# A change to a kernel

A Trainium2 kernel in raw Bass. Each change is traced through the code before it is run; then its result is given, and at the end why.

## The inputs

From the reference program:

~~~python
kernel_name = 'mk_early_fusion_d1_tok_img512_r4_4524a9'
~~~

The reference program's inputs, by name, type and shape:

~~~text
x: float32 [64, 3, 96, 96]
txt: float32 [64, 128, 128]
L0_tok_W_main: float32 [64, 768]
L0_tok_b_main: float32 [64]
L0_tok_W_sx: float32 [16, 768]
L0_tok_b_sx: float32 [16]
L0_tok_W_sy: float32 [16, 768]
L0_tok_b_sy: float32 [16]
L0_tok_ln_g: float32 [128]
L0_tok_ln_b: float32 [128]
L0_attn_Wqkv: float32 [384, 128]
L0_attn_bqkv: float32 [384]
L0_attn_Wproj: float32 [128, 128]
L0_attn_bproj: float32 [128]
L0_ffn_ln1_g: float32 [128]
L0_ffn_ln1_b: float32 [128]
L0_ffn_wq: float32 [128, 128]
L0_ffn_wk: float32 [128, 128]
L0_ffn_wv: float32 [128, 128]
L0_ffn_wo: float32 [128, 128]
L0_ffn_ln2_g: float32 [128]
L0_ffn_ln2_b: float32 [128]
L0_ffn_wr: float32 [128, 64]
L0_ffn_w1: float32 [64, 128, 512]
L0_ffn_b1: float32 [64, 512]
L0_ffn_w2: float32 [64, 512, 128]
L0_ffn_b2: float32 [64, 128]
~~~

## The kernel

This version passes the check below. Parts that the changes do not touch are left out, as marked.

~~~python
from contextlib import ExitStack
import concourse.bass as bass
from concourse import mybir
F32 = mybir.dt.float32
U32 = mybir.dt.uint32
BF16 = mybir.dt.bfloat16
ALU = mybir.AluOpType
ACT = mybir.ActivationFunctionType
AX = mybir.AxisListType
B = 64
NP = 6
IMG = 36
TXT = 128
N = IMG + TXT
H = 128
# ... lines 16 to 18 left out
E = 64
# ... lines 20 to 23 left out
CHOICES = B * N * 2
SCALE = HD ** -0.5
EPS = 1e-5
GRP = 16
# ... lines 28 to 33 left out
BLOCKS_MAX = (E + (CHOICES - 1) // 128 + 3) // 4 * 4
RING = 4
WRING = 8
BIG = 65536.0
BUFS = 4
SPLIT = HALF // 16 * 16
PARTS = ((0, SPLIT), (SPLIT, HALF))
def program(nc, x, txt, w_tok, b_tok, ln_g, ln_b, moves, ident_d, tri, rope, w_qk0, b_qk0, w_v0, b_v0,
            w_o0, w_qk1, one_row, w_v1, w_o1, g1, be1, g2, be2, w_r, w1, b1, w2, b2, out):
    with ExitStack() as ctx:
        def sb(name, shape, dt=F32):
            return ctx.enter_context(nc.sbuf_tensor(name, shape, dt))
        def sem(name):
            return ctx.enter_context(nc.semaphore(name))
        tokens = nc.dram_tensor("tokens", [B, IMG, H], F32).ap()
        slots_x = nc.dram_tensor("slots_x", [SLOTS + 128, ROW], F32).ap()
        scratch = nc.dram_tensor("scratch", [8, E], F32).ap()
        choice_y = nc.dram_tensor("choice_y", [CHOICES, H], F32).ap()
        ps = ctx.enter_context(nc.psum_tensor("ps", [128, 8, 512], F32))
        ident = sb("ident", [128, 128])
        trif = sb("trif", [HALF, HALF])
        trib = sb("trib", [HALF, HALF], BF16)
        allb = sb("allb", [HALF, HALF], BF16)
        movem = sb("movem", [128, 4, 128])
        wtok = sb("wtok", [128, 6, 128])
        btok = sb("btok", [128, 1])
        lng = sb("lng", [2 * IMG, H])
        lnb = sb("lnb", [2 * IMG, H])
        ropet = sb("ropet", [128, 8, N])
        bqk0 = sb("bqk0", [128, 8])
        ropeb = sb("ropeb", [128, 4, N])
        wqk0 = sb("wqk0", [128, 8, 128])
        wv0 = sb("wv0", [128, 128])
        bv0 = sb("bv0", [HALF, H])
        wo0 = sb("wo0", [128, 2, H])
        wqk1 = sb("wqk1", [128, 4, 128])
        onerow = sb("onerow", [128, 1])
        wv1 = sb("wv1", [128, 128])
        wo1 = sb("wo1", [128, 2, H])
        g1c = sb("g1c", [128, 1])
        be1c = sb("be1c", [128, 1])
        g2r = sb("g2r", [HALF, H])
        be2r = sb("be2r", [HALF, H])
        wr = sb("wr", [128, E])
        iota = sb("iota", [HALF, E])
        zeros = sb("zeros", [128, 2 * ROW])
        mhalf = sb("mhalf", [128, 8])
        b1c = sb("b1c", [128, E, FC])
        def two(name, shape, dt=F32):
            return [sb(f"{name}{p}", shape, dt) for p in range(2)]
        hin = two("hin", [HALF, 2, H])
        h1 = two("h1", [HALF, 2, H])
        xin = two("xin", [HALF, 2, H])
        xm = two("xm", [HALF, 2, H])
        xh = two("xh", [HALF, 2, H])
        xh2 = two("xh2", [HALF, 2, H])
        x2 = two("x2", [HALF, 2, 2, ROW])
        ln = range(3)
        stat = [two(f"stat{l}", [HALF, 2, 6]) for l in ln]
        mv = [two(f"mv{l}", [HALF, 2, 2]) for l in ln]
        ve = [two(f"ve{l}", [HALF, 2, 2]) for l in ln]
        rs = [two(f"rs{l}", [HALF, 2, 2]) for l in ln]
        xhT = two("xhT", [128, N])
        x2T = two("x2T", [128, N])
        wide = sb("wide", [128, 9344])
        rt = [wide[:, i * 8 * N:(i + 1) * 8 * N].rearrange("p (g n) -> p g n", g=8) for i in range(2)]
        qk = two("qk", [128, 4, N])
        qkb = two("qkb", [128, 4, N], BF16)
        keys = [wide[:, (i + 2) * 8 * N:(i + 3) * 8 * N].rearrange("p (j g n) -> p j g n", j=4, g=2) for i in range(2)]
        spare = wide[:, 32 * N:32 * N + 32 * H]
        qm = two("qm", [128, 2, N])
        mx = two("mx", [HALF, 2, NH * 32])
        va = two("va", [HALF, 2, NH, 32])
        big = two("big", [128, FC * CAP])
        pT = [b[0:HALF, :].rearrange("p (s h n) -> p s h n", s=2, h=NH) for b in big]
        cut = lambda b, o, n: big[b][:, o:o + n]
        ex = [cut(0, i * ROW, ROW) for i in range(RING)]
        eT = [cut(0, 516 + i * 128, 128) for i in range(2)]
        hT = [cut(0, 772 + i * F, F).rearrange("p (f c) -> p f c", f=FC) for i in range(2)]
        wring = wide[:, 0:2 * WRING * F].rearrange("p (b w) -> p b w", b=WRING)
        w1c = [wide[:, (2 * WRING + i) * F:(2 * WRING + i + 1) * F] for i in range(2)]
        count64 = cut(0, 772, BLOCKS_MAX)
        ended = cut(0, 772 + BLOCKS_MAX, BLOCKS_MAX)
# ... lines 117 to 124 stand in the diff
        oT = two("oT", [128, 2, N])
        lg = two("lg", [HALF, 2, E])
        v8 = two("v8", [HALF, 2, 8])
        i8 = two("i8", [HALF, 2, 8], U32)
        dif = sb("dif", [HALF, 2 * B])
        ix = two("ix", [HALF, 2, 2])
        oh = two("oh", [HALF, 2, 2, E], BF16)
        ohs = two("ohs", [HALF, 2, E], BF16)
        before = two("before", [HALF, 2, E])
        taken = two("taken", [HALF, E])
        sel = two("sel", [HALF, 2, 2, E])
        pos = two("pos", [HALF, 2, 2])
        mnp = two("mnp", [HALF, 2, 2])
        slf = two("slf", [HALF, 2, 2])
        scu = two("scu", [HALF, 2, 2], U32)
        off = two("off", [HALF, 2, 2])
        store = sb("store", [128, 2 * B * H])
        resid = store[0:HALF, :].rearrange("p (t c) -> p t c", c=H)
        gate = sb("gate", [HALF, 2 * B * 2])
        weight = [t[:, :, :].rearrange("p t e -> p (t e)") for t in before]
        def early(o, shape):
            n = shape[1] * (shape[2] if len(shape) > 2 else 1) * (shape[3] if len(shape) > 3 else 1)
            flat_part = spare[0:shape[0], o:o + n]
            if len(shape) == 2:
                return flat_part
            if len(shape) == 3:
                return flat_part.rearrange("p (a b) -> p a b", a=shape[1])
            return flat_part.rearrange("p (a b c) -> p a b c", a=shape[1], b=shape[2])
        xs = [store[0:ROWS, i * 4608:(i + 1) * 4608].rearrange("p (c y w) -> p c y w", c=3, y=16) for i in range(2)]
        xr = store[0:ROWS, 2 * 4608:3 * 4608].rearrange("p (j f) -> p j f", j=NP)
        xT = [wide[:, 8 * N + i * 576:8 * N + (i + 1) * 576].rearrange("p (g c) -> p g c", g=2) for i in range(2)]
        tokT = early(0, [128, 2, 288])
        gpad = early(576, [128, GRP, 8, 8])
        tok = early(1600, [2 * IMG, 8, H])
        tok2 = early(2624, [2 * IMG, 8, H])
        tstat = early(3648, [2 * IMG, 8, 6])
        tmv = early(3696, [2 * IMG, 8, 2])
        tve = early(3712, [2 * IMG, 8])
        trs = early(3720, [2 * IMG, 8])
        eu = [sb(f"eu{p}", [128, 1], U32) for p in range(RING)]
        number = [sb(f"number{p}", [128, 1]) for p in range(RING)]
        own = sb("own", [E, 2 * E])
        nblk = sb("nblk", [E, 4])
        ringw = sb("ringw", [E, 2])
        end_u = sb("end_u", [1, E], U32)
        flat = [b[0:HALF, :] for b in big] + [spare[0:HALF, p * 16 * H:(p + 1) * 16 * H] for p in range(2)]
        yl = [f[:, 0:8 * H].rearrange("p (t k c) -> p t k c", t=4, k=2) for f in flat]
        fin = [f[:, 8 * H:12 * H].rearrange("p (t c) -> p t c", t=4) for f in flat]
        tmpd = [f[:, 12 * H:16 * H].rearrange("p (t c) -> p t c", t=4) for f in flat]
        patch_consts_in = sem("patch_consts_in")
        consts_in = sem("consts_in")
        xs_in = [sem(f"xs_in{i}") for i in range(2)]
        memset_done = sem("memset_done")
        iota_done = sem("iota_done")
        tables_step = sem("tables_step")
        slots_zeroed = sem("slots_zeroed")
        choices_zeroed = sem("choices_zeroed")
        patch_rows = sem("patch_rows")
        patch_ps = sem("patch_ps")
        patch_sb = sem("patch_sb")
        emb_ps = sem("emb_ps")
        emb_sb = sem("emb_sb")
        tokT_ps = sem("tokT_ps")
        tokT_sb = sem("tokT_sb")
        tok_ps = sem("tok_ps")
        tok_sb = sem("tok_sb")
        tok_stat = sem("tok_stat")
        tok_step = sem("tok_step")
        tok_norm = sem("tok_norm")
        tok_out = sem("tok_out")
        waits_passed = sem("waits_passed")
        def sems(name):
            return [sem(f"{name}{p}") for p in range(2)]
        hin_in = sems("hin_in")
        stat_step = [sems(f"stat_step_{l}") for l in ln]
        ve_ready = [sems(f"ve_ready_{l}") for l in ln]
        rs_ready = [sems(f"rs_ready_{l}") for l in ln]
        xh_ready = sems("xh_ready")
        xin_ready = sems("xin_ready")
        xh2_step = sems("xh2_step")
# ... lines 205 to 230 left out
        lg_ready = sems("lg_ready")
        top_step = sems("top_step")
        idx_ready = sems("idx_ready")
        ohs_ready = sems("ohs_ready")
        weight_step = sem("weight_step")
        cnt_ps = sems("cnt_ps")
        taken_ready = sem("taken_ready")
        cnt_read = sems("cnt_read")
        slot_step = sems("slot_step")
        scu_ready = sems("scu_ready")
        gate_done = sem("gate_done")
        scat_out = sems("scat_out")
        weights_in = [sem(f"weights_in{p}") for p in range(4)]
        weights_ready = sem("weights_ready")
        rows_in = [sem(f"rows_in{p}") for p in range(RING)]
        number_done = sem("number_done")
        number_used = sem("number_used")
        table_step = sem("table_step")
        table_ps = sem("table_ps")
        eT_ps = sem("eT_ps")
        eT_ready = sem("eT_ready")
        h_ps = sem("h_ps")
        gelu_done = sem("gelu_done")
        ey_ps = sem("ey_ps")
        ey_ready = sem("ey_ready")
        ey_out = [sem(f"ey_out{p}") for p in range(RING)]
        yl_in = [sem(f"yl_in{p}") for p in range(BUFS)]
        fin_step = sem("fin_step")
        fin_ready = sem("fin_ready")
        fin_out = [sem(f"fin_out{p}") for p in range(BUFS)]
        patch_consts = [
            (ident[:, :], ident_d), (movem[:, :, :], moves.rearrange("s p n -> p s n")),
            (wtok[:, :, :], w_tok.rearrange("(k p) n -> p k n", p=128)), (btok[:, :], b_tok),
            (lng[:, :], ln_g.broadcast_to([2 * IMG, H])), (lnb[:, :], ln_b.broadcast_to([2 * IMG, H])),
        ]
        consts = [
            (trif[:, :], tri), (ropet[:, :, :], rope), (bqk0[:, :], b_qk0),
            (wqk0[:, :, :], w_qk0), (wv0[:, :], w_v0), (bv0[:, :], b_v0.broadcast_to([HALF, H])), (wo0[:, :, :], w_o0),
            (wqk1[:, :, :], w_qk1), (onerow[:, :], one_row), (wv1[:, :], w_v1),
            (wo1[:, :, :], w_o1), (g1c[:, :], g1), (be1c[:, :], be1), (g2r[:, :], g2.broadcast_to([HALF, H])),
            (be2r[:, :], be2.broadcast_to([HALF, H])), (wr[:, :], w_r), (b1c[:, :, :], b1),
        ]
        def c1(n):
            return n + 1
        def c2(n, a):
            return n * 2 + (a + 1)
        def c4(n, a, s):
            return n * 4 + (2 * a + s + 1)
        def c8(n, a, s, half):
            return n * 8 + (4 * a + 2 * s + half + 1)
        def n2(it, p):
            return it * 2 + (p + 1)
        def settled(eng):
            eng.sem_inc(waits_passed, 1)
        R = [ps[:, 4 * p:4 * p + 4, :] for p in range(2)]
        def bank(p, b, rows, c0, c1):
            return ps[0:rows, 4 * p + b, c0:c1]
        def schedule(eng, half, tail):
            last = B // 2 - 1
            def pair(n, more=True):
                half((1, 0, n), (0, 0, n))
                half((0, 1, n), (1, 0, n))
                half((1, 1, n), (0, 1, n))
                half((0, 0, n + 1), (1, 1, n), more)
            half((0, 0, 0), None)
            pair(0)
            with eng.Fori(1, last) as n:
                pair(n)
            pair(last, False)
            tail(last)
        def patch_order(eng, patches, tokens_of):
            last = B // GRP // 2 - 1
            patches(0, 0)
            with eng.Fori(0, last) as m:
                patches(m, 1)
                tokens_of(m, 0)
                patches(m + 1, 0)
                tokens_of(m, 1)
            patches(last, 1)
            tokens_of(last, 0, False)
# ... lines 311 to 321 stand in the diff
            with eng.Fori(0, last) as m:
# ... lines 323 to 329 stand in the diff
            second_part(last, 2, look[2])
            second_part(last, 3, look[3])
        def entries(eng, table, n, largest):
            return nc.values_load_multi_w_load_instructions(
                table[:, bass.ds(n, RING)], [eng.engine], min_val=0, max_val=largest,
                skip_runtime_bounds_check_because="the table is clamped on the chip")[1]
        def first(n):
            return isinstance(n, int) and n == 0
        block = ctx.enter_context(nc.Block())
        @block.sync
        def _(sp):
            for s in fin_out:
                sp.sem_inc(s, 32)
            for dst, src in patch_consts:
                sp.dma_start(dst, src).then_inc(patch_consts_in, 16)
            def load_patches(m, i):
                for b in range(GRP):
                    sp.dma_start(xs[i][b * NP:(b + 1) * NP, :, :, :],
                                 x[bass.ds((m * 2 + i) * GRP + b, 1)].rearrange("b c (i y) w -> (b i) c y w", y=16)
                                 ).then_inc(xs_in[i], 16)
            for i in range(2):
                load_patches(0, i)
            for dst, src in consts:
                sp.dma_start(dst, src).then_inc(consts_in, 16)
            with sp.Fori(0, B // GRP // 2 - 1) as m:
                for i in range(2):
                    sp.wait_ge(patch_rows, n2(m, i) + 1)
                    load_patches(m + 1, i)
            def load_image(p, image):
                sp.dma_start(hin[p][0:IMG, 0, :], tokens[image, :, :].rearrange("o n c -> (o n) c")).then_inc(hin_in[p], 16)
                sp.dma_start(hin[p][IMG:HALF, 0, :], txt[image, 0:HALF - IMG, :].rearrange("o n c -> (o n) c")
                             ).then_inc(hin_in[p], 16)
                sp.dma_start(hin[p][:, 1, :], txt[image, HALF - IMG:TXT, :].rearrange("o n c -> (o n) c")
                             ).then_inc(hin_in[p], 16)
            sp.wait_ge(tok_out, 16 + 16)
            for p in range(2):
                load_image(p, bass.ds(p, 1))
            sp.wait_ge(tok_out, 16 * 4 + 16)
            with sp.Fori(0, B // 2 - 1) as n:
                for p in range(2):
                    sp.wait_ge(h_ready[p], c2(n, 0))
                    load_image(p, bass.ds(n * 2 + (2 + p), 1))
            for p in range(2):
                sp.wait_ge(h_ready[p], c2(B // 2 - 1, 1))
            def load_weights(m, b):
                e = bass.ds(m * WRING + b, 1)
                done = weights_in[b % 4]
                sp.dma_start(wring[:, b, 0:F], w1[e, :, :].rearrange("o h f -> (o h) f")).then_inc(done, 16)
                sp.dma_start(wring[:, b, F:2 * F].rearrange("p (f h) -> p f h", h=H),
                             w2[e, :, :].rearrange("o (q c) h -> (o q) c h", c=FC)).then_inc(done, 16)
                sp.dma_start(b2r[:, b, :], b2[e, :].broadcast_to([128, H])).then_inc(done, 16)
            def landed(m, b):
                sp.wait_ge(weights_in[b % 4], m * 96 + 48 * (b // 4 + 1))
                sp.sem_inc(weights_ready, 1)
            for b in range(WRING):
                load_weights(0, b)
                if b >= 3:
                    landed(0, b - 3)
            sp.wait_ge(table_step, 13)
            with sp.Fori(0, E // WRING - 1) as m:
                for b in range(WRING):
                    done = sp.value_load(end_u[0:1, bass.ds(m * WRING + b, 1)], min_val=3, max_val=BLOCKS_MAX + 2)
                    sp.wait_ge(ey_ready, done)
                    settled(sp)
                    load_weights(m + 1, b)
                    if b >= 3:
                        landed(m + 1, b - 3)
                    else:
                        landed(m, b + WRING - 3)
            for b in range(WRING - 3, WRING):
                landed(E // WRING - 1, b)
            with sp.Fori(0, B // 8) as it:
                for p in range(BUFS):
                    sp.wait_ge(fin_ready, it * BUFS + (p + 1 + BUFS))
                    o = out.rearrange("b (t q) c -> q (b t) c", t=2)
                    for q0, q1 in PARTS:
                        sp.dma_start(o[q0:q1, bass.ds(it * 16 + 4 * p, 4), :], fin[p][q0:q1, :, :]).then_inc(fin_out[p], 16)
            for p in range(BUFS):
                sp.wait_ge(fin_out[p], 32 * (B // 8) + 32)
        @block.tensor
        def _(pe):
# ... lines 411 to 520 left out
            def idle_products(p, count):
                for _ in range(count):
# ... lines 523 to 620 left out
            def block_tables():
                pe.wait_ge(table_step, 6)
                pe.matmul(ps[0:E, 6, 0:1], own[:, E:2 * E], nblk[:, 2:3], start=True, stop=True)
                pe.matmul(ps[0:1, 6, E:2 * E], nblk[:, 2:3], own[:, E:2 * E], start=True, stop=True).then_inc(table_ps, 1)
                pe.wait_ge(table_step, 8)
                pe.matmul(ps[0:1, 6, 0:BLOCKS_MAX], ringw[:, 0:1], ended[0:E, :], start=True, stop=True)
                pe.matmul(ps[0:1, 6, BLOCKS_MAX:2 * BLOCKS_MAX], ringw[:, 1:2], ended[0:E, :], start=True, stop=True)
                pe.matmul(ps[0:1, 7, 0:BLOCKS_MAX], nblk[:, 2:3], ended[0:E, :], start=True, stop=True).then_inc(table_ps, 1)
                pe.wait_ge(table_step, 13)
            block_tables()
            def turn_slots(m, p, look):
# ... lines 632 to 634 left out
            def first_product(m, p, look):
# ... lines 636 to 640 left out
            def second_product(m, p, b):
                pe.wait_ge(ey_ready, m * 4 + p + 1)
                for f in range(FC):
                    if f == 0:
                        pe.wait_ge(gelu_done, m * 16 + (4 * p + 4) + 1)
                    ins = pe.matmul(ps[:, 6 + p % 2, 0:128], hT[p % 2][:, f, :],
                                    wring[:, bass.ds(b, 1), F + f * H:F + (f + 1) * H].rearrange("p o h -> p (o h)"),
                                    start=(f == 0), stop=(f == FC - 1))
                ins.then_inc(ey_ps, 1)
            block_order(pe, lambda m: entries(pe, now_u, m * RING + RING, WRING - 1), turn_slots, first_product, second_product)
        @block.scalar
        def _(act):
# ... lines 653 to 656 left out
            with act.Fori(0, 2) as it:
                for i in range(2):
# ... lines 659 to 666 left out
                    act.dma_start(slots_x[0:SLOTS, :].rearrange("(e s) h -> e s h", e=E)[
                        :, bass.ds((it * 2 + i) * part, part), :].rearrange("e (s w) h -> e s (w h)", w=2),
# ... lines 669 to 699 left out
            def half(light, heavy, more=True):
# ... lines 701 to 727 left out
                if la == 1:
                    act.wait_ge(qk_copied[lp], lnum * 2 + 2)
                    spread_keys(lp, 1, lnum)
                    if lp == 1:
                        act.dma_start(choice_y.rearrange("(n q r) c -> n q r c", q=HALF, r=8)[bass.ds(lnum, 1)].rearrange(
# ... lines 733 to 750 left out
            def load_rows(p, at):
                act.dma_start(ex[p][:, :], slots_x[bass.ds(at, 128), :]).then_inc(rows_in[p], 16)
            act.wait_ge(table_step, 13)
# ... lines 754 to 756 left out
            for p, at in enumerate(entries(act, row_u, 0, SLOTS)):
                load_rows(p, at)
            def hidden(m, p, look):
                for f in range(FC):
# ... lines 761 to 763 left out
                    act.activation(hT[p % 2][:, f, :], ps[:, 2 + f, 0:128], ACT.Gelu_apprx_tanh,
                                   bias=b1c[:, bass.ds(look[0], 1), f]).then_inc(gelu_done, 1)
            def following_rows(m, p, look):
                if not (isinstance(m, int) and m == BLOCKS_MAX // RING - 1):
                    act.wait_ge(number_done, m * 4 + p + 1)
                    load_rows(p, look[1])
            block_order(act, lambda m: list(zip(entries(act, expert_u, m * RING + RING, E - 1), entries(act, row_u, m * RING + RING, SLOTS))),
                        lambda m, p, look: None, hidden, following_rows)
            for p in range(RING):
                act.wait_ge(ey_out[p], 16 * (BLOCKS_MAX // RING) + 16)
            y = choice_y.rearrange("(t q k) c -> q t k c", q=HALF, k=2)
            with act.Fori(0, B // 8) as it:
                for p in range(BUFS):
                    act.wait_ge(fin_ready, it * BUFS + (p + 1))
                    for q0, q1 in PARTS:
                        act.dma_start(yl[p][q0:q1, :, :, :], y[q0:q1, bass.ds(it * 16 + 4 * p, 4)]).then_inc(yl_in[p], 16)
        @block.gpsimd
        def _(pool):
# ... lines 782 to 788 left out
            with pool.Fori(0, 4) as it:
                pool.wait_ge(tok_norm, it * 2 + 1)
                settled(pool)
                pool.tensor_scalar(tve[:, :], tmv[:, :, 1], EPS, None, ALU.add).then_inc(tok_step, 1)
# ... lines 793 to 800 left out
                pool.tensor_tensor(tok[:, :, :], tok2[:, :, :], b, ALU.add).then_inc(tok_step, 1)
                pool.wait_ge(tok_step, it * 4 + 4)
                settled(pool)
                pool.dma_start(tokens[bass.ds(it * GRP, GRP), :, :].rearrange("(q b) n c -> (b n) q c", b=2),
# ... lines 805 to 807 left out
            def deviations(l, p, n):
                pool.wait_ge(stat_step[l][p], n * 2 + 2)
                settled(pool)
                pool.tensor_scalar(ve[l][p][:, :, 0], mv[l][p][:, :, 1], EPS, None, ALU.add).then_inc(ve_ready[l][p], 1)
# ... lines 812 to 815 left out
            def deviations_twice(p, n):
                pool.wait_ge(stat_step[1][p], n * 2 + 2)
                settled(pool)
                pool.tensor_scalar(ve[1][p][:, :, 1], mv[1][p][:, :, 1], 1.0 + EPS, EPS * EPS, ALU.mult, ALU.add
# ... lines 820 to 830 left out
            def expert_rows(p, n):
                pool.wait_ge(h_ready[p], c2(n, 1))
                pool.tensor_tensor(resid[:, bass.ds(n * 4 + 2 * p, 2), :], h1[p][:, :, :], xm[p][:, :, :], ALU.add
# ... lines 834 to 842 left out
                pool.tensor_scalar(x2[p][:, :, :, H], x2[p][:, :, :, H], float(4 * N), None, ALU.add)
                pool.wait_ge(xh2_step[p], n * 2 + 2)
                pool.tensor_tensor(x2[p][:, :, :, 0:H], xh2[p][:, :, None, :].broadcast_to([HALF, 2, 2, H]),
                                   be2r[:, None, None, :].broadcast_to([HALF, 2, 2, H]), ALU.add).then_inc(x2_ready[p], 1)
            def scatter(p, n):
# ... lines 848 to 850 left out
                for t in range(2):
                    for k in range(2):
                        pool.indirect_dma_start(slots_x[0:SLOTS, :], bass.IndirectOffsetOnAxis(ap=scu[p][:, t, k:k + 1], axis=0),
                                                x2[p][:, t, k, :], None, bounds_check=SLOTS - 1, oob_is_err=False
                                                ).then_inc(scat_out[p], 16)
            def half(light, heavy, more=True):
# ... lines 857 to 868 left out
                else:
                    if more:
                        pool.wait_ge(rope_step[lp], lnum * 3 + 3)
                        pool.tensor_tensor(qk[lp][:, :, :], rt[lp][:, 0:4, :], rt[lp][:, 4:8, :], ALU.add
# ... lines 873 to 875 left out
            def tail(n):
                expert_rows(1, n)
                pool.iota(count64[0:E, :], [[1, BLOCKS_MAX]], base=0, channel_multiplier=0,
# ... lines 879 to 890 left out
            def write_rows(m, p):
                pool.wait_ge(number_done, m * RING + (p + 1))
                pool.wait_ge(ey_out[p], m * 16 + 16)
                settled(pool)
                pool.tensor_scalar(eu[p][:, :], number[p][:, :], BIG, None, ALU.add).then_inc(number_used, 1)
                pool.wait_ge(number_used, m * RING + (p + RING + 1))
                pool.wait_ge(ey_ready, m * RING + (p + 3))
                settled(pool)
                pool.indirect_dma_start(choice_y[:, :], bass.IndirectOffsetOnAxis(ap=eu[p][:, 0:1], axis=0),
                                        ey[p][:, :], None, bounds_check=CHOICES - 1, oob_is_err=False
                                        ).then_inc(ey_out[p], 16)
            pool.sem_inc(number_used, RING)
            with pool.Fori(0, BLOCKS_MAX // RING) as it:
                for p in range(RING):
                    write_rows(it, p)
        @block.vector
        def _(dve):
# ... lines 908 to 965 left out
            for g in range(4):
                dve.tensor_scalar(ropeb[:, g, :], ropet[:, g, :], bqk0[:, g:g + 1], None, ALU.mult)
                dve.tensor_scalar(rt[0][:, g, :], ropet[:, 4 + g, :], bqk0[:, 4 + g:5 + g], onerow[:, 0:1] if g >= 2 else 0.0,
                                  ALU.mult, ALU.add).then_inc(tables_step, 1)
            dve.wait_ge(tables_step, 5)
            dve.tensor_tensor(ropeb[:, :, :], ropeb[:, :, :], rt[0][:, 0:4, :], ALU.add).then_inc(tables_step, 1)
# ... lines 972 to 987 left out
            def add_residual(p, a, n):
# ... lines 989 to 994 left out
                dve.tensor_tensor((h1 if a == 0 else xm)[p][:, :, :],
                                  bank(p, 2, HALF, 0, 2 * H).rearrange("p (t c) -> p t c", t=2),
                                  (hin if a == 0 else xin)[p][:, :, :], ALU.add).then_inc(h_ready[p], 1)
# ... lines 998 to 1004 left out
            def top_two(p, n):
# ... lines 1006 to 1014 left out
                dve.tensor_tensor(dif[:, bass.ds(n * 4 + 2 * p, 2)], v8[p][:, :, 1], v8[p][:, :, 0], ALU.subtract
                                  ).then_inc(idx_ready[p], 1)
            def one_hot(p, n):
# ... lines 1018 to 1025 left out
                dve.tensor_tensor(ohs[p][:, :, :], oh[p][:, :, 0, :], oh[p][:, :, 1, :], ALU.add).then_inc(ohs_ready[p], 1)
            def read_counts(p, n):
                dve.wait_ge(cnt_ps[p], c1(n))
                dve.wait_ge(taken_ready, n * 2 + (p + 1))
                dve.tensor_tensor(before[p][:, :, :], bank(p, 2, HALF, 2 * H, 2 * H + 2 * E).rearrange("p (t e) -> p t e", t=2),
                                  taken[p][:, None, :].broadcast_to([HALF, 2, E]), ALU.add)
                dve.tensor_tensor(taken[1 - p][:, :], bank(p, 2, HALF, 2 * H + 2 * E, 2 * H + 3 * E), taken[p][:, :], ALU.add
# ... lines 1033 to 1035 left out
            def find_slots(p, n):
                kept = gate[:, bass.ds(n * 8 + 4 * p, 4)]
# ... lines 1038 to 1040 left out
                dve.tensor_reduce(pos[p][:, :, :], sel[p][:, :, :, :], AX.X, ALU.add).then_inc(slot_step[p], 1)
                dve.wait_ge(slot_step[p], n * 4 + 2)
                dve.tensor_scalar(kept, pos[p][:, :, :].rearrange("p t k -> p (t k)"), float(CAP), None, ALU.is_lt)
                dve.tensor_scalar(mnp[p][:, :, :], pos[p][:, :, :], float(CAP - 1), None, ALU.min).then_inc(slot_step[p], 1)
                dve.wait_ge(slot_step[p], n * 4 + 3)
                dve.scalar_tensor_tensor(slf[p][:, :, :], ix[p][:, :, :], float(STRIDE), mnp[p][:, :, :], ALU.mult, ALU.add)
                dve.tensor_scalar(off[p][:, :, :].rearrange("p t k -> p (t k)"), kept, -BIG, BIG, ALU.mult, ALU.add
# ... lines 1048 to 1051 left out
                dve.tensor_tensor(scu[p][:, :, :], slf[p][:, :, :], off[p][:, :, :], ALU.add).then_inc(scu_ready[p], 1)
            def choice_weights():
                both = gate[:, :].rearrange("p (c k) -> p c k", k=2)
                dve.wait_ge(weight_step, 1)
                dve.tensor_scalar(weight[1], weight[0], 1.0, None, ALU.add).then_inc(weight_step, 1)
# ... lines 1057 to 1073 left out
            def look_at_image(p, n):
                dve.wait_ge(hin_in[p], n * 48 + 48)
                statistics(0, p, n, hin)
            def normalize_image(p, n):
                normalize(0, p, n, hin, 0, xh, xh_ready)
            def rotate(p, n):
                for m in range(2):
                    dve.wait_ge(qkv_ps[p], n * 3 + (m + 1))
                    dve.tensor_tensor(rt[p][:, 4 * m:4 * m + 4, :].rearrange("p (b g) n -> p b (g n)", b=2),
                                      R[p][:, 2 * m:2 * m + 2, 0:2 * N],
                                      ropet[:, 4 * m:4 * m + 4, :].rearrange("p (b g) n -> p b (g n)", b=2), ALU.mult
                                      ).then_inc(rope_step[p], 1)
                    if m == 0:
                        dve.wait_ge(rope_step[p], n * 3 + 1)
                        dve.tensor_tensor(rt[p][:, 0:4, :], rt[p][:, 0:4, :], ropeb[:, :, :], ALU.add).then_inc(rope_step[p], 1)
                dve.wait_ge(rope_step[p], n * 3 + 3)
                dve.tensor_tensor(qkb[p][:, :, :], rt[p][:, 0:4, :], rt[p][:, 4:8, :], ALU.add).then_inc(qkb_ready[p], 1)
                dve.tensor_tensor(va[p][:, :, :, 0:HD],
                                  ps[0:HALF, 4 * p:4 * p + 2, 2 * N:2 * N + H].rearrange("p t (h d) -> p t h d", d=HD),
                                  bv0[:, :].rearrange("p (h d) -> p h d", d=HD)[:, None, :, :].broadcast_to([HALF, 2, NH, HD]),
                                  ALU.add).then_inc(v_ready0[p], 1)
            def weighted_means(p, a, n):
                dve.wait_ge(den_step[p], n * 6 + (3 * a + 3))
                dve.tensor_tensor(oT[p][:, :, :].rearrange("p g n -> p (g n)"), bank(p, 0, 128, 0, 2 * N), rc[p][:, 0:2 * N],
                                  ALU.mult).then_inc(oT_ready[p], 1)
            def half(light, heavy, more=True):
                lp, la, lnum = light
                next_image = heavy and heavy[1] == 1 and not (isinstance(heavy[2], int) and heavy[2] == B // 2 - 1)
                if la == 1:
                    add_residual(lp, 0, lnum)
                    statistics(1, lp, lnum, h1)
                    if not first(lnum):
                        top_two(lp, lnum - 1)
                    normalize(1, lp, lnum, h1, 1, xh, xh_ready)
                    if not first(lnum):
                        one_hot(lp, lnum - 1)
                    if next_image:
                        look_at_image(heavy[0], heavy[2] + 1)
                    if not first(lnum):
                        read_counts(lp, lnum - 1)
                        find_slots(lp, lnum - 1)
                else:
                    if next_image:
                        look_at_image(heavy[0], heavy[2] + 1)
                    if not first(lnum):
                        add_residual(lp, 1, lnum - 1)
                        statistics(2, lp, lnum - 1, xm)
                    if more:
                        rotate(lp, lnum)
                for s in range(2):
                    if more:
                        for i in range(2):
                            maxima(lp, la, lnum, s, i)
                    if s == 0 and next_image:
                        normalize_image(heavy[0], heavy[2] + 1)
                if heavy:
                    denominators(*heavy)
                if more:
                    dve.wait_ge(mT_ps[lp], c2(lnum, la))
                    if la == 0:
                        dve.wait_ge(qk_roped[lp], c1(lnum))
                    dve.tensor_tensor(qm[lp][:, :, :], qk[lp][:, 0:2, :],
                                      bank(lp, 0, 128, 0, 2 * N).rearrange("p (g n) -> p g n", g=2), ALU.add
                                      ).then_inc(qm_ready[lp], 1)
                if heavy:
                    reciprocals(*heavy)
                    weighted_means(*heavy)
            def tail(n):
                add_residual(1, 1, n)
                statistics(2, 1, n, xm)
                for p in range(2):
                    top_two(p, n)
                    one_hot(p, n)
                for p in range(2):
                    read_counts(p, n)
                    find_slots(p, n)
            for p in range(2):
                dve.wait_ge(hin_in[p], 48)
                statistics(0, p, 0, hin)
            for p in range(2):
                normalize(0, p, 0, hin, 0, xh, xh_ready)
            schedule(dve, half, tail)
            def block_tables():
# ... lines 1157 to 1166 stand in the diff
                dve.tensor_scalar(nblk[:, 1:2], nblk[:, 0:1], 1.0 / 128, None, ALU.mult).then_inc(table_step, 1)
                dve.wait_ge(table_step, 3)
                dve.tensor_scalar(own[:, 0:STEPS - 1], iota[0:E, 1:STEPS], nblk[:, 1:2], None, ALU.is_lt
                                  ).then_inc(table_step, 1)
                dve.wait_ge(table_step, 4)
                dve.tensor_reduce(nblk[:, 3:4], own[:, 0:STEPS - 1], AX.X, ALU.add).then_inc(table_step, 1)
                dve.wait_ge(table_step, 5)
                dve.tensor_scalar(nblk[:, 2:3], nblk[:, 3:4], 1.0, None, ALU.add).then_inc(table_step, 1)
                dve.wait_ge(table_ps, 1)
                dve.tensor_copy(nblk[:, 3:4], ps[0:E, 6, 0:1]).then_inc(table_step, 1)
                dve.tensor_scalar(end_u[:, :], ps[0:1, 6, E:2 * E], 2.0, None, ALU.add)
                dve.wait_ge(iota_done, 4)
                dve.wait_ge(table_step, 7)
                dve.tensor_scalar(ended[0:E, :], count64[0:E, :], nblk[:, 3:4], None, ALU.is_ge).then_inc(table_step, 1)
                dve.wait_ge(table_ps, 2)
                past, turn_of, begun = ps[0:1, 6, 0:BLOCKS_MAX], ps[0:1, 6, BLOCKS_MAX:2 * BLOCKS_MAX], ps[0:1, 7, 0:BLOCKS_MAX]
# ... lines 1183 to 1191 stand in the diff
                dve.scalar_tensor_tensor(chunk, past, float(STRIDE), chunk, ALU.mult, ALU.add).then_inc(table_step, 1)
                dve.wait_ge(table_step, 12)
                dve.tensor_scalar(at(row_u, 0), chunk, float(SLOTS), None, ALU.min).then_inc(table_step, 1)
            block_tables()
            def copy_slots(m, p, look):
                dve.wait_ge(weights_ready, look[2])
                if not (first(m) and p < 2):
                    dve.wait_ge(h_ps, m * 16 + (4 * p - 4))
                dve.tensor_copy(w1c[p % 2].rearrange("p (f q) -> p f q", f=FC),
                                wring[:, bass.ds(look[0], 1), 0:F].rearrange("p o (q f) -> p (o f) q", f=FC))
                dve.wait_ge(eT_ps, m * 4 + p + 1)
                dve.tensor_copy(eT[p % 2][:, :], ps[:, p % 2, 0:128]).then_inc(eT_ready, 1)
                dve.wait_ge(number_used, m * RING + (p + 1))
                dve.tensor_copy(number[p][:, :], ex[p][:, H:ROW]).then_inc(number_done, 1)
            def results(m, p, look):
                dve.wait_ge(ey_out[p], m * 16 + 16)
# ... lines 1208 to 1218 stand in the diff
                for p in range(BUFS):
                    dve.wait_ge(yl_in[p], it * 32 + 32)
                    dve.wait_ge(fin_out[p], it * 32 + 32)
                    for t in range(4):
                        ins = dve.scalar_tensor_tensor(tmpd[p][:, t, :], yl[p][:, t, 0, :],
                                                       gate[:, bass.ds(it * 32 + (8 * p + 2 * t), 1)],
                                                       resid[:, bass.ds(it * 16 + (4 * p + t), 1), :].rearrange("p o c -> p (o c)"),
                                                       ALU.mult, ALU.add)
                    ins.then_inc(fin_step, 1)
                    dve.wait_ge(fin_step, it * BUFS + (p + 1))
                    for t in range(4):
                        ins = dve.scalar_tensor_tensor(fin[p][:, t, :], yl[p][:, t, 1, :],
                                                       gate[:, bass.ds(it * 32 + (8 * p + 2 * t + 1), 1)], tmpd[p][:, t, :],
                                                       ALU.mult, ALU.add)
                    ins.then_inc(fin_ready, 1)
def host_layout(i):
    import numpy as np
    f = {k: np.asarray(v) for k, v in i.items()}
    a = {"x": f["x"], "txt": f["txt"]}
    w = np.zeros((3, 16, 16, H), np.float32)
    w[..., 0:64] = f["L0_tok_W_main"].reshape(64, 3, 16, 16).transpose(1, 2, 3, 0)
    sx = f["L0_tok_W_sx"].reshape(16, 3, 16, 16).transpose(1, 2, 3, 0)
    sy = f["L0_tok_W_sy"].reshape(16, 3, 16, 16).transpose(1, 2, 3, 0)
    w[:, :, 8:, 64:80] = sx[:, :, :8]
    w[:, :, :8, 80:96] = sx[:, :, 8:]
    w[:, 8:, :, 96:112] = sy[:, :8]
    w[:, :8, :, 112:128] = sy[:, 8:]
    a["w_tok"] = w.reshape(768, H)
    a["b_tok"] = np.concatenate([f["L0_tok_b_main"], f["L0_tok_b_sx"], f["L0_tok_b_sx"], f["L0_tok_b_sy"],
                                 f["L0_tok_b_sy"]])[:, None]
    a["ln_g"], a["ln_b"] = f["L0_tok_ln_g"][None], f["L0_tok_ln_b"][None]
    moves = np.zeros((4, H, H), np.float32)
    for s, (src, dst) in enumerate([(80, 64), (64, 80), (112, 96), (96, 112)]):
        for c in range(16):
            moves[s, src + c, dst + c] = 1
    a["moves"] = moves
    a["ident_d"] = np.eye(128, dtype=np.float32)
    before = np.triu(np.ones((HALF, HALF), np.float32), 1)
    a["tri"] = before
    freqs = np.float32(1.0) / np.float32(10000.0) ** (np.arange(0, HD, 2, dtype=np.float32) / np.float32(HD))
    ang = np.outer(np.arange(N, dtype=np.float32), freqs).astype(np.float32)
    cos, sin = np.cos(ang).T, np.sin(ang).T
    rope = np.zeros((128, 8, N), np.float32)
    for j in range(4):
        for d in range(HD):
            rope[32 * j + d, 0:4] = cos[d // 2]
            rope[32 * j + d, 4:8] = sin[d // 2] if d % 2 else -sin[d // 2]
    a["rope"] = rope
    def heads(wt, other=False):
        wt = wt.reshape(wt.shape[0], NH, HD)
        if other:
            wt = wt.reshape(-1, NH, HD // 2, 2)[..., ::-1].reshape(-1, NH, HD)
        o = np.zeros((wt.shape[0], NH, 32), np.float32)
        o[:, :, :HD] = wt
        return o.reshape(-1, 2, 128)
    wq, wk, wv = (f["L0_attn_Wqkv"][n * H:(n + 1) * H].T for n in range(3))
    bq, bk, bv = (f["L0_attn_bqkv"][n * H:(n + 1) * H] for n in range(3))
    a["w_qk0"] = np.concatenate([heads(wq), heads(wk), heads(wq, True), heads(wk, True)], 1)
    a["b_qk0"] = np.concatenate([heads(bq[None]), heads(bk[None]), heads(bq[None], True), heads(bk[None], True)], 1)[0].T
    a["w_v0"], a["b_v0"] = wv, bv[None]
    def heads_in(wt):
        return heads(wt.T).transpose(2, 1, 0)
    a["w_o0"] = heads_in(f["L0_attn_Wproj"].T)
    a["w_o0"][HD, 0] = f["L0_attn_bproj"]
    a["w_qk1"] = np.concatenate([heads(f["L0_ffn_wq"]), heads(f["L0_ffn_wk"])], 1)
    one = np.zeros((128, 1), np.float32)
    one[HD::32] = 1
    a["one_row"] = one
    a["w_v1"], a["w_o1"] = f["L0_ffn_wv"], heads_in(f["L0_ffn_wo"])
    a["g1"], a["be1"] = f["L0_ffn_ln1_g"][:, None], f["L0_ffn_ln1_b"][:, None]
    a["g2"], a["be2"] = f["L0_ffn_ln2_g"][None], f["L0_ffn_ln2_b"][None]
    a["w_r"], a["w1"], a["w2"], a["b2"] = f["L0_ffn_wr"], f["L0_ffn_w1"], f["L0_ffn_w2"], f["L0_ffn_b2"]
    a["b1"] = f["L0_ffn_b1"].reshape(E, 128, FC).transpose(1, 0, 2)
    return {k: np.ascontiguousarray(v) for k, v in a.items()}
_ORDER = ["x", "txt", "w_tok", "b_tok", "ln_g", "ln_b", "moves", "ident_d", "tri", "rope", "w_qk0", "b_qk0",
          "w_v0", "b_v0", "w_o0", "w_qk1", "one_row", "w_v1", "w_o1", "g1", "be1", "g2", "be2", "w_r", "w1", "b1",
          "w2", "b2"]
def kernel(**inputs):
    import concourse.bacc as _bacc
    from concourse import mybir as _mybir
# ... lines 1299 to 1307 left out
~~~

## The check

Each version is built for the chip and then run in the instruction-level simulator with its race detector on. The run must end, and the outputs must be finite and agree with the reference within bounds. A version can fail by a data race, a semaphore race, a deadlock, NaN or inf, wrong values, a read of memory that it has not written, or a refusal by the build. The simulator fills memory that was never written with NaN and refuses most reads of bytes that still belong to an earlier tile. The race detector takes semaphore waits and drains, with what follows from them, as order. Queue order serves between TensorE's matmuls and transposes, except in the row-tile case below; on another engine it does not order a compute instruction's write after an earlier compute instruction's read, whatever the distance. It also counts as data races, when nothing orders them, two engines on one PSUM bank and 32-partition quadrant, reads included; two matmuls from different row tiles of one tiling mode into one bank and quadrant; and two Pool instructions in which different Q7 cores both read or both write the same 16 partitions, the cores being counted from each operand's start partition. A wait on an engine's compute instruction covers its earlier compute instructions. Most reads of SBUF or PSUM bytes last written under another tensor's name are refused, padding included.

## Change 1, to the kernel above

~~~diff
--- before.py
+++ after.py
@@ -117,8 +117,12 @@
         chunk = cut(0, 772 + 2 * BLOCKS_MAX, BLOCKS_MAX)[0:1, :]
         ey = [cut(0, 1796 + i * H, H) for i in range(RING)]
         b2r = cut(1, 0, WRING * H).rearrange("p (b h) -> p b h", h=H)
-        tab = cut(1, WRING * H, 5 * (BLOCKS_MAX + RING)).rearrange("p (t n) -> p t n", t=5)
-        row_u, now_u, soon_u, expert_u, wait_u = (tab[0:1, t, :].bitcast(U32) for t in range(5))
+        tab = cut(1, WRING * H, 6 * (BLOCKS_MAX + RING)).rearrange("p (t n) -> p t n", n=BLOCKS_MAX + RING)
+        row_u, expert_u = (tab[0:1, t, :].bitcast(U32) for t in range(2))
+        now_flat = hin[0][0:1, :, :].rearrange("p t c -> p (t c)")[:, 0:BLOCKS_MAX + RING]
+        now_u = now_flat.bitcast(U32)
+        record = tab[0:1, 2:6, :].rearrange("p t n -> p (t n)").bitcast(U32)
+        soon_f, now_f, wait_f = (record[:, t::4] for t in range(3))
         sums = two("sums", [128, BLOCKS, 32])
         inv = two("inv", [128, BLOCKS])
         rc = two("rc", [128, 32 * BLOCKS])
@@ -311,11 +315,12 @@
             tokens_of(last, 1, False)
         def block_order(eng, ahead, turned, first_part, second_part):
             def step(m, p, look):
-                first_part(m + (p + 1) // RING, (p + 1) % RING, look[p])
-                turned(m + (p + 2) // RING, (p + 2) % RING, look[p])
-                second_part(m, p, look[p])
+                here = look[p]() if callable(look[p]) else look[p]
+                first_part(m + (p + 1) // RING, (p + 1) % RING, here)
+                turned(m + (p + 2) // RING, (p + 2) % RING, here)
+                second_part(m, p, here)
             last = BLOCKS_MAX // RING - 1
-            look = ahead(-1)
+            look = [l() if callable(l) else l for l in ahead(-1)]
             turned(0, 0, look[2])
             first_part(0, 0, look[3])
             turned(0, 1, look[3])
@@ -323,7 +328,7 @@
                 look = ahead(m)
                 for p in range(RING):
                     step(m, p, look)
-            look = ahead(last)
+            look = [l() if callable(l) else l for l in ahead(last)]
             step(last, 0, look)
             step(last, 1, look)
             first_part(last, 3, look[2])
@@ -1157,10 +1162,11 @@
                 dve.tensor_tensor(own[:, 0:E], taken[0][0:E, :], ident[0:E, 0:E], ALU.mult)
                 dve.tensor_tensor(own[:, E:2 * E], trif[0:E, 0:E], ident[0:E, 0:E], ALU.add)
                 dve.memset(ringw[:, 0:1], 1.0)
-                dve.memset(tab[0:1, 0:4, :], 0.0)
-                dve.memset(wait_u, 1)
+                dve.memset(tab[0:1, :, :], 0.0)
+                dve.memset(now_flat, 0.0)
                 dve.tensor_reduce(nblk[:, 3:4], ident[0:E, WRING - 1:E:WRING], AX.X, ALU.add).then_inc(table_step, 1)
                 dve.wait_ge(table_step, 1)
+                dve.memset(wait_f, 1)
                 dve.tensor_scalar(ringw[:, 1:2], nblk[:, 3:4], -float(WRING), 1.0, ALU.mult, ALU.add)
                 dve.tensor_reduce(nblk[:, 0:1], own[:, 0:E], AX.X, ALU.add).then_inc(table_step, 1)
                 dve.wait_ge(table_step, 2)
@@ -1183,9 +1189,10 @@
                 at = lambda table, o: table[:, o:o + BLOCKS_MAX]
                 dve.tensor_tensor(chunk, count64[0:1, :], begun, ALU.subtract).then_inc(table_step, 1)
                 dve.tensor_scalar(at(expert_u, 3), past, float(E - 1), None, ALU.min)
-                dve.tensor_scalar(at(wait_u, 2), past, 1.0, float(E), ALU.add, ALU.min)
+                dve.tensor_scalar(at(wait_f, 2), past, 1.0, float(E), ALU.add, ALU.min)
                 dve.tensor_copy(at(now_u, 4), turn_of)
-                dve.tensor_copy(at(soon_u, 2), turn_of).then_inc(table_step, 1)
+                dve.tensor_copy(at(now_f, 4), turn_of)
+                dve.tensor_copy(at(soon_f, 2), turn_of).then_inc(table_step, 1)
                 dve.wait_ge(table_step, 10)
                 dve.tensor_scalar(chunk, chunk, 128.0, float(LASTROW), ALU.mult, ALU.min).then_inc(table_step, 1)
                 dve.wait_ge(table_step, 11)
@@ -1208,11 +1215,15 @@
                 dve.wait_ge(ey_ps, m * 4 + p + 2)
                 dve.tensor_tensor(ey[p][:, :], ps[:, 6 + p % 2, 0:128],
                                   b2r[:, bass.ds(look[1], 1), :].rearrange("p o h -> p (o h)"), ALU.add).then_inc(ey_ready, 1)
-            def needed(m):
-                return nc.values_load_multi_w_load_instructions(
-                    wait_u[:, bass.ds(m * RING + RING, RING)], [dve.engine], min_val=1, max_val=E)[1]
-            block_order(dve, lambda m: list(zip(entries(dve, soon_u, m * RING + RING, WRING - 1),
-                                                entries(dve, now_u, m * RING + RING, WRING - 1), needed(m))),
+            def looked_up(m, p):
+                why = "the table is clamped on the chip"
+                soon, now, wait, _ = nc.values_load_multi_w_load_instructions(
+                    record[:, bass.ds((m * RING + RING + p) * 4, 4)], [dve.engine], min_val=0, max_val=E,
+                    skip_runtime_bounds_check_because=why)[1]
+                return (nc.s_assert_within(soon, 0, WRING - 1, skip_runtime_bounds_check_because=why),
+                        nc.s_assert_within(now, 0, WRING - 1, skip_runtime_bounds_check_because=why),
+                        nc.s_assert_within(wait, 1, E, skip_runtime_bounds_check_because=why))
+            block_order(dve, lambda m: [lambda p=p: looked_up(m, p) for p in range(RING)],
                         copy_slots, lambda m, p, look: None, results)
             choice_weights()
             with dve.Fori(0, B // 8) as it:
~~~

### Trace

1. The hunks in order.
 - Tables: `tab` grows from 5 to 6 rows. `row_u` and `expert_u` become rows 0 and 1, `now_u` moves to `hin[0]`, and `record` covers rows 2 to 5 with `soon_f`, `now_f`, `wait_f` as stride-4 views.
 - `block_order`: entries of `look` may be callables, resolved per step or all at once outside the loop.
 - The last `ahead(last)` gets the same treatment.
 - `block_tables` on the vector engine, first part: memsets of all of `tab`, of `now_flat`, and of `wait_f` after `table_step` 1.
 - `block_tables`, second part: writes to `wait_f`, `now_u`, `now_f`, `soon_f`.
 - Vector look-ups: `needed` gives way to `looked_up`, one four-word load per step.

2. Sizes. CHOICES = 64·164·2 = 20992, so BLOCKS_MAX = (64 + 163 + 3)//4·4 = 228, and with RING each row has 232 words. `tab` starts at 1024 and ends at 1024 + 1392 = 2416, where it ended at 2184. `pT` views each `big` as s=2, h=NH, n. With HD = 16 implied by the eight heads in 128 channels and n = 164, that is 2624 words. `tab` fits. `now_flat` takes 232 of the 256 words in `hin[0][0:1,:,:]`. `rearrange(..., n=232)` gives t = 6. These views close.

3. Does the longer `tab` run into another live buffer? In `big[1]` the printed users are `pT[1]`, `b2r` at 0..1024, `tab`, and `flat[1]` (to 2048). Words 2184..2416 previously belonged only to `pT[1]`. The vector engine's tail runs `add_residual(1, 1, n)`, which consumes the attention product of image pair 1, and `block_tables` follows. Its wait lines are partly left out, but the residual is read from `bank(p, 2, ...)`, downstream of the products that read all of `pT[1]`. The old memset into the same buffer needed this order for its own words as well, and these extra words have the same last readers.

4. Who owns the `hin[0]` bytes before the new memset? The sync engine's last load of pair 0 is n = 31, and `look_at_image` waits `hin_in[p]` at n·48+48, so the load has landed. The printed readers are vector-side: `statistics(0, ...)`, `normalize(0, ...)` and `add_residual(p, 0, n)`. A later vector write after these reads needs a wait, since queue order does not serve. In the tail, `find_slots` waits `slot_step[p]` at n·4+2, a count raised by vector instructions issued after the last `hin[0]` read. A wait on an engine's compute instruction covers its earlier compute instructions, so the read is ordered before `dve.memset(now_flat, 0.0)`. No later load goes to `hin`: the sync loop of images has ended. The bytes are then written and read under the name hin0, so the foreign-name refusal does not arise.

5. Write order inside the tables. `memset(tab)` and `memset(now_flat)` precede the reduction that raises `table_step` to 1. The wait for 1 follows, then `memset(wait_f, 1)`. The engine's waits for 2, 3, 4, 5 and 7 stand before the later table writes. Thus the memset of ones is ordered before `at(wait_f, 2)`, and the zeros before every copy. The neighbouring writes `wait_f`, `now_f`, `soon_f` touch words 4i+2, 4i+1 and 4i, which are disjoint. The `now_u` write goes to a different tensor. The added copy carries no increment, so the counts to 13 are unchanged; the `soon_f` copy raises the step for which `wait_ge(table_step, 10)` waits, covering its predecessors.

6. Contents. `soon_f` is filled at 2..229, `now_f` at 4..231, `wait_f` at 2..229; positions 0, 1, 230 and 231 of `wait_f` keep 1. These match the old placements. Word 4i+3 is never copied but was memset to zero, so the four-word load reads no NaN. Its range 0..E admits 0. The later narrowing to 0..7 and 1..64 agrees with the old ranges. The source `turn_of` is read twice from PSUM by the vector engine alone. The tensor engine's next work there waits for `table_step` 13, so no bank conflict appears. A 32-bit strided SBUF output is element-aligned, as the Trainium skill's SBUF page requires.

7. Look-up indices. At m = -1, the offset is 4p: 0, 4, 8, 12. In the loop at m = 0, p = 0 it is 16, record entry 4, where the old code read entry m·4+4 = 4. At m = 30, p = 2 the entry is 126, offset 504. At m = 56, p = 3 the offset is 924, ending at 928 = 4·232 exactly. Nothing is out of bounds.

8. Does the Python closure capture a wrong p or m? `lambda p=p` fixes p, and m is the parameter of that call of `ahead`. In the loop, `step` calls `look[p]()` once and passes the tuple to all three parts. Outside, the list comprehension resolves all four before `turned(0, 0, look[2])`. For the tensor and scalar engines the entries are register values or zip tuples, so these should take the `else` branch. Order in the tuple is soon, now, wait; `copy_slots` uses `look[0]` and `look[2]`, `results` uses `look[1]`. All agree.

9. Are the readers ordered after the table writes? The tensor engine and the scalar engine wait `table_step` 13 before their loads, and the vector engine itself waited at 10 and 12 after the record writes. At the far end, `fin[1]` and `tmpd[1]` occupy 1024..2048, over `row_u`, `expert_u` and part of `record`. Their first write follows `yl_in[1]`. The scalar engine issues that load after its last row and expert look-ups and after `ey_out`, which depends on the vector engine's `ey_ready` from its final steps. That orders the overwrites after both engines' loads. `now_u` in `hin[0]` is not overlaid at all.

10. Registers: the vector loop body now has four loaded words at a time instead of twelve; the prologue and epilogue hold sixteen. The register limit is not printed and the Trainium skill does not say. The keyword passed to `s_assert_within` is likewise a builder matter that the printed code cannot settle.

11. Weighing. No step found an unordered access, a wrong index or an unwritten word. The riskiest new access is the memset of `hin[0]` after its last residual read, closed by `dve.wait_ge(slot_step[p], n * 4 + 2)` in the tail. The remaining doubt is a builder refusal of the new calls, or a left-out line still using a removed name. The forecast is a pass.

Verdict before the run: it passes the check (chance of passing: 83 in 100).

### Result

The version was refused by the build.

~~~text
loaded_wait: it waits on a semaphore against a value that is loaded from memory and that nothing bounds; a chip waits for ever on a negative one: load it with value_load(min_val=, max_val=), which asserts them, or wait against max(value, 0): ['DVE_tmp_load_big1_5096', 'DVE_tmp_load_big1_5105', 'DVE_tmp_load_big1_5143', 'DVE_tmp_load_big1_5196', 'DVE_tmp_load_big1_5239', 'DVE_tmp_load_big1_5290', 'DVE_tmp_load_big1_5335', 'DVE_tmp_load_big
~~~

## Trying a fix

The message, cut after several register names, refuses DVE waits against loaded values that nothing bounds. `copy_slots` runs `dve.wait_ge(weights_ready, look[2])`, and `look[2]` is the third word loaded from `record`, a view of `tab` in `big1`. The old `needed` loaded it with `min_val=1, max_val=E` and no skip, so a runtime assertion bounded it. The change skips that assertion twice: in the four-word load and in `nc.s_assert_within(wait, 1, E, skip_runtime_bounds_check_because=why)`, which sets off the refusal. A repair has to restore a runtime bound before the wait. The narrowing line is the place: it restores 1..E for the one word used as a count. Asserting the load would also check three words that no wait uses. `soon` and `now` only index `wring` and `b2r`; the sync engine's `done` comes from a bounded `value_load`.

~~~diff
--- before.py
+++ after.py
@@ -1223,5 +1223,5 @@
                 return (nc.s_assert_within(soon, 0, WRING - 1, skip_runtime_bounds_check_because=why),
                         nc.s_assert_within(now, 0, WRING - 1, skip_runtime_bounds_check_because=why),
-                        nc.s_assert_within(wait, 1, E, skip_runtime_bounds_check_because=why))
+                        nc.s_assert_within(wait, 1, E))
             block_order(dve, lambda m: [lambda p=p: looked_up(m, p) for p in range(RING)],
                         copy_slots, lambda m, p, look: None, results)
~~~

Without the skip, `s_assert_within` should emit the runtime assertion for 1..E on each loaded `wait` register before `copy_slots` waits on it. The table holds 1 in its padding and at least 1, at most 64, elsewhere, so the assertion holds. The packed load, the views and all semaphore counts stay. The risk is that the build credits only assertions made by the load itself, or that a later check shows a race hidden until now. A pass is more likely. Chance of passing: 81 in 100.

The patched version passed the check.

The run confirms that an emitted assertion of 1 to 64 in `s_assert_within` satisfies the build, even with the load's own check skipped; the patched version was not run on a chip. The patch cures the fault for the check. It adds no semaphore wait and keeps the packed load, giving up only the skipped check on `wait`, an assertion that the old `needed` also had. The printed code shows no second place to mend.

## Why change 1 failed

A semaphore wait may take a loaded value only where an emitted assertion or arithmetic keeps it from being negative. The rule comes from the build's message. Before the change, the load in `needed` asserted the range. A range declared with `skip_runtime_bounds_check_because` enforces nothing, even where the table's contents happen to lie inside it.

On a chip. The build refuses this version, so no program exists and nothing reaches a chip.

The trace in hindsight. Step 6 stopped short: "The later narrowing to 0..7 and 1..64 agrees with the old ranges." It compared the numbers and not whether anything enforced them. Step 8 traced `look[2]` into `copy_slots` but did not ask what an unenforced value does in `wait_ge`. Step 10 then set the keyword aside as "a builder matter that the printed code cannot settle".

The printed code showed the contrast. The `entries` loads, which skip the check, serve as buffer indices and row offsets, while the values used in waits, `needed` and the sync engine's `value_load(..., min_val=3, max_val=BLOCKS_MAX + 2)`, carried bounds with no skip. That the build refuses the difference comes from the message; that dropping one skip is enough comes from the run of the patched version.

The counts in steps 2 and 7 (228, 232, 2416, 928) recount correctly. Step 6 miscounts the reads of `turn_of`: the new code reads it three times, for `now_u`, `now_f` and `soon_f`, not twice; all three are on the vector engine, so its conclusion about the bank does not change. Step 11 named a refusal of the new calls as a doubt but not its cause.

To carry over. When a change merges or moves loads whose values feed a semaphore wait, check that the waited value is still bounded by an assertion that is emitted or by arithmetic. Here a range declared with `skip_runtime_bounds_check_because` did not count.
